# A change to a kernel

A Trainium2 kernel in Tile for eight cores. Each change is traced through the code before it is run; then its result is given, and at the end why.

## The inputs

From the reference program:

~~~python
kernel_name = 'mk_xattn_ffn_d1_seqx_r4_258176'
~~~

The reference program's inputs, by name, type and shape, before any split over the cores:

~~~text
x: bfloat16 [32, 100, 256]
ctx_1024: bfloat16 [32, 361, 256]
L0_xattn_Wq: bfloat16 [256, 256]
L0_xattn_bq: bfloat16 [256]
L0_xattn_Wk: bfloat16 [256, 256]
L0_xattn_bk: bfloat16 [256]
L0_xattn_Wv: bfloat16 [256, 256]
L0_xattn_bv: bfloat16 [256]
L0_xattn_gamma: bfloat16 [256]
L0_xattn_beta: bfloat16 [256]
L0_ffn_ln_g: bfloat16 [256]
L0_ffn_ln_b: bfloat16 [256]
L0_ffn_rW: bfloat16 [256, 8]
L0_ffn_rb: bfloat16 [8]
L0_ffn_W1: bfloat16 [8, 256, 512]
L0_ffn_b1: bfloat16 [8, 512]
L0_ffn_W2: bfloat16 [8, 512, 256]
L0_ffn_b2: bfloat16 [8, 256]
~~~

## The kernel

This version passes the check below.

~~~python
from concourse import mybir
import concourse.bass as bass
from concourse.libnrt import (
    PhysicalAddress,
    get_dma_mask_from_physical,
    logical_to_physical_core_id,
)
F = mybir.ActivationFunctionType
A = mybir.AluOpType
X = mybir.AxisListType.X
BF = mybir.dt.bfloat16
F32 = mybir.dt.float32
I32 = mybir.dt.int32
EPS = 1e-5
NB, SQ, SK, D, H, DH, E, HF = 4, 100, 361, 256, 16, 16, 8, 512
T = NB * SQ
KW = 368
CORES = ("core_a", "core_b", "hbm")
def input_shard_spec():
    return {"x": (CORES, None, None), "ctx_1024": (CORES, None, None)}
def rows(t):
    return t[:].flatten_outer_dims()
def to_rank0(arm):
    rank = arm.logical % 8
    dst = logical_to_physical_core_id(arm.logical - rank, arm.node_id_4 & 1, trn_type="TRN2")
    pa = PhysicalAddress.from_phys(dst)
    assert pa.rid == arm.pa.rid
    masks = []
    for r in range(1, 8):
        src = logical_to_physical_core_id(arm.logical - rank + r, arm.node_id_4 & 1, trn_type="TRN2")
        masks.append(get_dma_mask_from_physical(src, dst))
    incs = sum(bin(m).count("1") for m in masks)
    return rank, pa, masks[rank - 1] if rank else 0, incs
def kernel(tc, ins, outs):
    nc = tc.nc
    with (
        tc.sbuf_pool(name="const", bufs=1) as cp,
        tc.sbuf_pool(name="work", bufs=2) as wk,
        tc.psum_pool(name="ps_st", bufs=2) as ps_st,
        tc.psum_pool(name="ps_mm", bufs=3) as ps_mm,
        tc.psum_pool(name="ps_av", bufs=1) as ps_av,
        tc.manual_schedule(engines={mybir.EngineType.Pool, mybir.EngineType.PE, mybir.EngineType.DVE, mybir.EngineType.Activation, mybir.EngineType.SP}),
    ):
        fast_path(tc, nc, ins, outs, cp, wk, ps_st, ps_mm, ps_av)
def fast_path(tc, nc, ins, outs, cp, wk, ps_st, ps_mm, ps_av):
    x = cp.tile([128, NB, D], BF, name="x")
    xin = rows(ins["x"])
    for b in range(NB):
        n = 4 if b < NB - 1 else 3
        nc.sync.dma_start(out=x[0:32 * n, b, :], in_=bass.AP(tensor=xin.tensor, offset=b * SQ * D, ap=[[25 * D, n], [D, 32], [1, D]]))
    nc.scalar.dma_start(out=x[96:121, NB - 1, :], in_=xin[NB * SQ - 25:NB * SQ, :])
    nc.scalar.dma_start(out=x[121:128, NB - 1, :], in_=xin[0:7, :])
    wn = {}
    for n in ("k", "q", "v"):
        wn[n] = cp.tile([128, 2, D], BF, name="wn" + n)
        nc.scalar.dma_start(out=wn[n][:], in_=ins["L0_xattn_W" + n][:].rearrange("(c p) i -> p c i", p=128))
    cT = [cp.tile([128, 2, KW], BF, name=f"cT{b}") for b in range(NB)]
    starts = [0, SK, 2 * SK, NB * SK - KW]
    ctx = rows(ins["ctx_1024"])
    for b in range(NB):
        nc.sync.dma_start_transpose(out=cT[b][:], in_=ctx[starts[b]:starts[b] + KW, :])
    ones = cp.tile([128, 128], BF, name="ones")
    nc.gpsimd.memset(ones[:], 1.0)
    ident = cp.tile([128, 128], BF, name="ident")
    nc.gpsimd.affine_select(out=ident[:], in_=ones[:], pattern=[[-1, 128]], compare_op=A.is_equal, fill=0.0, base=0, channel_multiplier=1)
    sel = cp.tile([128, 4, 25], BF, name="sel")
    nc.gpsimd.tensor_copy(sel[:], ident[:].rearrange("p (g r) -> p g r", r=32)[:, :, 0:25])
    mh = cp.tile([128, 2 * NB], F32, name="mh")
    nc.gpsimd.memset(mh[:], -0.5)
    mi = cp.tile([128, 4], I32, name="mi")
    nc.gpsimd.iota(mi[:], pattern=[[-16, 4]], base=64, channel_multiplier=1)
    vr = cp.tile([38, 128], BF, name="vr")
    nc.scalar.dma_start(out=vr[32:34, :], in_=ins["L0_xattn_bq"][:].rearrange("(c p) -> c p", p=128))
    nc.scalar.dma_start(out=vr[34:36, :], in_=ins["L0_ffn_ln_g"][:].rearrange("(c p) -> c p", p=128))
    nc.scalar.dma_start(out=vr[36:38, :], in_=ins["L0_ffn_ln_b"][:].rearrange("(c p) -> c p", p=128))
    nc.scalar.dma_start(out=vr[0:32, :], in_=ins["L0_ffn_b1"][:].rearrange("e (c p) -> (e c) p", p=128))
    mi2 = cp.tile([128, 4], I32, name="mi2")
    nc.vector.tensor_scalar(mi2[:], mi[:], 63, None, A.bitwise_and)
    mask = cp.tile([128, 4], F32, name="mask")
    nc.vector.tensor_scalar(mask[:], mi2[:], 16.0, None, A.is_lt)
    mv1 = cp.tile([128, NB, 2], F32, name="mv1")
    rs1 = cp.tile([128, NB], F32, name="rs1")
    dec = cp.tile([128, NB, D], BF, name="dec")
    def ln1(lo, hi):
        for b in range(lo, hi):
            st = wk.tile([128, 6], F32, name="bst")
            nc.vector.bn_stats(st[:], x[:, b, :])
            nc.vector.bn_aggr(mv1[:, b, :], st[:])
        ve1 = wk.tile([128, NB], F32, name="ve1")
        nc.vector.tensor_scalar(ve1[:, lo:hi], mv1[:, lo:hi, 1], EPS, None, A.add)
        nc.gpsimd.tensor_tensor(rs1[:, lo:hi], ve1[:, lo:hi], mh[:, lo:hi], A.pow)
        for b in range(lo, hi):
            nc.vector.tensor_scalar(dec[:, b, :], x[:, b, :], mv1[:, b, 0:1], rs1[:, b:b + 1], A.subtract, A.mult)
    ln1(0, 1)
    bv = cp.tile([128, D], BF, name="bv")
    gam = cp.tile([128, D], BF, name="gam")
    bet = cp.tile([128, D], BF, name="bet")
    rb = cp.tile([SQ, E], BF, name="rb")
    for t, n in ((bv, "L0_xattn_bv"), (bet, "L0_xattn_beta"), (gam, "L0_xattn_gamma"), (rb, "L0_ffn_rb")):
        nc.sync.dma_start(out=t[:], in_=ins[n][:].partition_broadcast(t.shape[0]))
    rW = cp.tile([128, 2, E], BF, name="rW")
    nc.sync.dma_start(out=rW[:], in_=ins["L0_ffn_rW"][:].rearrange("(c p) e -> p c e", p=128))
    b2 = cp.tile([E, D], BF, name="b2")
    nc.sync.dma_start(out=b2[:], in_=ins["L0_ffn_b2"][:, :])
    w1 = [cp.tile([128, 4, 2, HF], BF, name=f"w1{h}") for h in range(2)]
    w2 = [cp.tile([128, 4, 4, D], BF, name=f"w2{h}") for h in range(2)]
    for h in range(2):
        es = slice(4 * h, 4 * h + 4)
        nc.sync.dma_start(out=w1[h][:], in_=ins["L0_ffn_W1"][es].rearrange("e (c p) f -> p e c f", p=128))
        nc.sync.dma_start(out=w2[h][:], in_=ins["L0_ffn_W2"][es].rearrange("e (c p) f -> p e c f", p=128))
    wT = {}
    def wtrans(n, eng):
        wT[n] = cp.tile([128, 2, D], BF, name="wT" + n)
        p = ps_mm.tile([128, 2, D], BF, name="mm")
        for i in range(2):
            for o in range(2):
                nc.tensor.transpose(p[:, i, 128 * o:128 * o + 128], wn[n][:, o, 128 * i:128 * i + 128], ident[:])
        eng(wT[n][:], p[:])
    wtrans("k", nc.scalar.copy)
    vps = ps_mm.tile([128, 38], BF, name="mm")
    nc.tensor.transpose(vps[:], vr[:], ident[0:38, 0:38])
    vT = cp.tile([128, 38], F32, name="vT")
    nc.vector.tensor_copy(vT[:], vps[:])
    b1c = lambda e, c: vT[:, 4 * e + c:4 * e + c + 1]
    bqc = lambda c: vT[:, 32 + c:33 + c]
    lgc = lambda c: vT[:, 34 + c:35 + c]
    lbc = lambda c: vT[:, 36 + c:37 + c]
    wtrans("q", nc.scalar.copy)
    kT = [cp.tile([128, 2, KW], BF, name=f"kT{b}") for b in range(NB)]
    va = [cp.tile([128, 3, H, 32], BF, name=f"va{b}") for b in range(NB)]
    for b in range(NB):
        nc.gpsimd.memset(va[b][:, :, :, DH:32], 0.0)
        nc.gpsimd.memset(va[b][:, :, :, DH:DH + 1], 1.0)
    unit = cp.tile([1, 4, 32], BF, name="unit")
    nc.gpsimd.memset(unit[:], 0.0)
    nc.gpsimd.memset(unit[:, :, DH:DH + 1], 1.0)
    NP = 8
    pts = [cp.tile([128, 3 * 800], BF, name=f"pt{i}") for i in range(NP)]
    io8 = cp.tile([SQ, E], F32, name="io8")
    io8i = cp.tile([SQ, E], I32, name="io8i")
    nc.gpsimd.iota(io8i[:], pattern=[[1, E]], base=0, channel_multiplier=0)
    nc.gpsimd.tensor_copy(io8[:], io8i[:])
    ee = cp.tile([SQ, NB], F32, name="ee")
    nc.gpsimd.memset(ee[:], 2.718281828459045)
    zz = cp.tile([E, 400], BF, name="zz")
    nc.gpsimd.memset(zz[:], 0.0)
    qm = [cp.tile([128, 2, 4, 100 * n], BF, name=f"qm{i}") for i, n in enumerate((1, 3))]
    def qproj(i):
        lo, hi = ((0, 1), (1, 4))[i]
        n = 100 * (hi - lo)
        dps = ps_mm.tile([128, 2, 512], BF, name="mm")
        for b in range(lo, hi):
            for c in range(2):
                nc.tensor.transpose(dps[:, c, (b - lo) * 128:(b - lo + 1) * 128], dec[:, b, 128 * c:128 * c + 128], ident[:])
        dT = cp.tile([128, 2, n], BF, name=f"dT{i}")
        for c in range(2):
            nc.vector.tensor_copy(dT[:, c, :].rearrange("p (g r) -> p g r", r=25), dps[:, c, 0:128 * (hi - lo)].rearrange("p (g r) -> p g r", r=32)[:, :, 0:25])
        for o in range(2):
            qps = ps_mm.tile([128, n], F32, name="mm")
            for c in range(2):
                nc.tensor.matmul(qps[:], wT["q"][:, c, 128 * o:128 * o + 128], dT[:, c, :], start=c == 0, stop=c == 1)
            qs = wk.tile([128, n], BF, name=f"qs{i}")
            nc.scalar.activation(qs[:], qps[:], F.Identity, bias=bqc(o))
            for m in range(4):
                nc.vector.tensor_scalar(qm[i][:, o, m, :], qs[:], mask[:, m:m + 1], None, A.mult)
    def qmask(b, r, o):
        return qm[0][r, o, :, :] if b == 0 else qm[1][r, o, :, (b - 1) * SQ:b * SQ]
    xb = cp.tile([128, NB, D], F32, name="xb")
    x1 = cp.tile([128, NB, D], F32, name="x1")
    mv2 = cp.tile([128, NB, 2], F32, name="mv2")
    mv3 = cp.tile([128, NB, 2], F32, name="mv3")
    rcd = cp.tile([128, NB, H], F32, name="rcd")
    s0 = cp.tile([128, NB, D], BF, name="s0")
    lg = cp.tile([SQ, NB, E], F32, name="lg")
    zT = [cp.tile([128, 2, 2 * SQ], BF, name=f"zT{g}") for g in range(2)]
    def kproj(b):
        for o in range(2):
            kps = ps_mm.tile([128, KW], F32, name="mm")
            for c in range(2):
                nc.tensor.matmul(kps[:], wT["k"][:, c, 128 * o:128 * o + 128], cT[b][:, c, :], start=c == 0, stop=c == 1)
            if b == 0:
                nc.scalar.copy(kT[b][:, o, :], kps[:])
            else:
                nc.vector.tensor_copy(kT[b][:, o, :], kps[:])
    def vproj(b):
        for c3 in range(3):
            vps = ps_mm.tile([128, D], F32, name="mm")
            for c in range(2):
                nc.tensor.matmul(vps[:], cT[b][:, c, 120 * c3:120 * c3 + 128], wT["v"][:, c, :], start=c == 0, stop=c == 1)
            nc.vector.tensor_tensor(va[b][:, c3, :, 0:DH], vps[:].rearrange("p (h d) -> p h d", h=H), bv[:].rearrange("p (h d) -> p h d", h=H), A.add)
        if b == NB - 1:
            nc.gpsimd.memset(va[b][0:KW - SK, 0, :, :], 0.0)
    def krows(b, c3):
        return 120 if c3 < 2 else (121 if b < NB - 1 else 128)
    def scores(b, o):
        pt = pts[(2 * b + o) % NP]
        for c3 in range(3):
            st = ps_st.tile([128, 2, 512], F32, name="st")
            for j in range(2):
                r = slice(64 * j, 64 * j + 64)
                nc.tensor.matmul(st[:, j, 0:400], kT[b][r, o, 120 * c3:120 * c3 + 128], qmask(b, r, o), start=True, stop=True)
            nc.scalar.activation(pt[:, 800 * c3:800 * c3 + 800].rearrange("p (j n) -> p j n", j=2), st[:, :, 0:400], F.Exp)
    def values(b, o, avp):
        pt = pts[(2 * b + o) % NP]
        if o == 0:
            nc.tensor.matmul(avp[:, 4 * SQ:512], unit[:].rearrange("p g c -> p (g c)"), ones[0:1, 0:512 - 4 * SQ], start=True, stop=True)
        for m in range(4):
            for c3 in range(3):
                k = krows(b, c3)
                for j in range(2):
                    g = 2 * o + j
                    c = 800 * c3 + 400 * j + 100 * m
                    nc.tensor.matmul(avp[32 * g:32 * g + 32, SQ * m:SQ * m + SQ], va[b][0:k, c3, 4 * g + m, :], pt[0:k, c:c + SQ], start=c3 == 0, stop=c3 == 2)
    def post(b):
        g, gb = divmod(b, 2)
        avp = avs[b]
        nc.gpsimd.tensor_tensor(xb[:, b, :], x[:, b, :], bet[:], A.add)
        tp = wk.tile([128, H, 32], F32, name="tp")
        nc.vector.transpose(out=tp[:], in_=avp[:].rearrange("p (r j) -> p j r", j=H))
        nc.vector.reciprocal(rcd[:, b, :], tp[:, :, DH])
        yield
        z = wk.tile([128, D], F32, name="z")
        nc.vector.tensor_tensor(z[:].rearrange("q (h d) -> q h d", h=H), tp[:, :, 0:DH], rcd[:, b, :].unsqueeze(2).to_broadcast([128, H, DH]), A.mult)
        r = wk.tile([128, D], F32, name="r")
        nc.vector.tensor_tensor(r[:], z[:], dec[:, b, :], A.add)
        st = wk.tile([128, 6], F32, name="bst")
        nc.vector.bn_stats(st[:], r[:])
        nc.vector.bn_aggr(mv2[:, b, :], st[:])
        ve = wk.tile([128, 1], F32, name="ve")
        nc.vector.tensor_scalar(ve[:], mv2[:, b, 1:2], EPS, None, A.add)
        rs = wk.tile([128, 1], F32, name="rs")
        nc.gpsimd.tensor_tensor(rs[:], ve[:], mh[:, 0:1], A.pow)
        yield
        n = wk.tile([128, D], F32, name="n")
        nc.vector.scalar_tensor_tensor(n[:], r[:], mv2[:, b, 0:1], gam[:], A.subtract, A.mult)
        nc.vector.scalar_tensor_tensor(x1[:, b, :], n[:], rs[:], xb[:, b, :], A.mult, A.add)
        yield
        st = wk.tile([128, 6], F32, name="bst")
        nc.vector.bn_stats(st[:], x1[:, b, :])
        nc.vector.bn_aggr(mv3[:, b, :], st[:])
        ve = wk.tile([128, 2], F32, name="ve3")
        nc.vector.tensor_scalar(ve[:, 0:1], mv3[:, b, 1:2], EPS, None, A.add)
        nc.vector.tensor_scalar(ve[:, 1:2], mv3[:, b, 1:2], 1.0 + EPS, EPS * EPS, A.mult, A.add)
        rs3 = wk.tile([128, 2], F32, name="rs3")
        nc.gpsimd.tensor_tensor(rs3[:], ve[:], mh[:, 0:2], A.pow)
        yield
        zn = wk.tile([128, D], BF, name="zn")
        nc.vector.tensor_scalar(zn[:], x1[:, b, :], mv3[:, b, 0:1], rs3[:, 1:2], A.subtract, A.mult)
        y = wk.tile([128, D], F32, name="y")
        nc.gpsimd.tensor_scalar(y[:], x1[:, b, :], mv3[:, b, 0:1], rs3[:, 0:1], A.subtract, A.mult)
        nc.gpsimd.tensor_tensor(s0[:, b, :], y[:], x1[:, b, :], A.add)
        yield
        zps = ps_mm.tile([128, 2, 128], BF, name="mm")
        for c in range(2):
            nc.tensor.transpose(zps[:, c, :], zn[:, 128 * c:128 * c + 128], ident[:])
        for c in range(2):
            nc.vector.tensor_scalar(zT[g][:, c, gb * SQ:(gb + 1) * SQ].rearrange("p (g r) -> p g r", r=25), zps[:, c, :].rearrange("p (g r) -> p g r", r=32)[:, :, 0:25], lgc(c), lbc(c), A.mult, A.add)
        yield
        lps = ps_mm.tile([SQ, E], F32, name="mm")
        for c in range(2):
            nc.tensor.matmul(lps[:], zT[g][:, c, gb * SQ:(gb + 1) * SQ], rW[:, c, :], start=c == 0, stop=c == 1)
        nc.vector.tensor_tensor(lg[:, b, :], lps[:], rb[:], A.add)
    wb = [cp.tile([128, 2, E, SQ], BF, name=f"wb{g}") for g in range(2)]
    wrT = [cp.tile([E, 2 * SQ], BF, name=f"wrT{g}") for g in range(2)]
    def route(g):
        bs = slice(2 * g, 2 * g + 2)
        m8 = wk.tile([SQ, 2, 8], F32, name="m8")
        ix = wk.tile([SQ, 2, 8], mybir.dt.uint32, name="ix")
        for i in range(2):
            nc.vector.max(m8[:, i, :], lg[:, 2 * g + i, :])
            nc.vector.max_index(ix[:, i, :], m8[:, i, :], lg[:, 2 * g + i, :])
        dl = wk.tile([SQ, 2], F32, name="dl")
        nc.vector.tensor_tensor(dl[:], m8[:, :, 1], m8[:, :, 0], A.subtract)
        e2 = wk.tile([SQ, 2], F32, name="e2")
        nc.gpsimd.tensor_tensor(e2[:], ee[:, 0:2], dl[:], A.pow)
        yield
        ixf = wk.tile([SQ, 2, 2], F32, name="ixf")
        nc.vector.tensor_copy(ixf[:], ix[:, :, 0:2])
        oh = wk.tile([SQ, 2, 2, E], F32, name="oh")
        for k in range(2):
            nc.vector.tensor_tensor(oh[:, k], io8[:].unsqueeze(1).to_broadcast([SQ, 2, E]), ixf[:, :, k:k + 1].to_broadcast([SQ, 2, E]), A.is_equal)
        dn = wk.tile([SQ, 2], F32, name="dn")
        nc.vector.tensor_scalar(dn[:], e2[:], 1.0, 1e-8, A.add, A.max)
        wt = wk.tile([SQ, 2, 2], F32, name="wt")
        nc.vector.reciprocal(wt[:, :, 0], dn[:])
        nc.vector.tensor_tensor(wt[:, :, 1], wt[:, :, 0], e2[:], A.mult)
        for k in range(2):
            nc.vector.tensor_tensor(oh[:, k], oh[:, k], wt[:, :, k:k + 1].to_broadcast([SQ, 2, E]), A.mult)
        wrt = wk.tile([SQ, 2, E], BF, name="wrt")
        nc.vector.tensor_tensor(wrt[:], oh[:, 0], oh[:, 1], A.add)
        yield
        wps = ps_mm.tile([E, 2, SQ], BF, name="mm")
        for i in range(2):
            nc.tensor.transpose(wps[:, i, :], wrt[:, i, :], ident[0:SQ, 0:SQ])
        nc.vector.tensor_copy(wrT[g][:], wps[:].rearrange("e b t -> e (b t)"))
        for i in range(2):
            yield
            for eh in range(2):
                wps = ps_mm.tile([128, 4, SQ], F32, name="mm")
                for e in range(4):
                    ex = 4 * eh + e
                    nc.tensor.matmul(wps[:, e, :], wrt[:, i, ex:ex + 1].to_broadcast([SQ, 128]), ident[0:SQ, 0:SQ], start=True, stop=True)
                (nc.scalar.copy if g == 0 else nc.vector.tensor_copy)(wb[g][:, i, 4 * eh:4 * eh + 4, :], wps[:])
    mine = [cp.tile([SQ, 2, D], BF, name=f"mine{g}") for g in range(2)]
    N = 2 * SQ
    def ffn(g):
        acc = ps_mm.tile([128, 2, N], F32, name="mm")
        nc.tensor.matmul(acc[:], zz[:, 0:128], zz[:], start=True, stop=False, skip_group_check=True)
        for o in range(2):
            nc.tensor.matmul(acc[:, o, :], b2[:, 128 * o:128 * o + 128], wrT[g][:], start=False, stop=False, skip_group_check=True)
        for e in range(E):
            yield
            hp = ps_st.tile([128, 2, 512], F32, name="st")
            hid = wk.tile([128, 4, N], BF, name="hid")
            for f in range(4):
                for c in range(2):
                    nc.tensor.matmul(hp[:, f // 2, N * (f % 2):N * (f % 2) + N], w1[e // 4][:, e % 4, c, 128 * f:128 * f + 128], zT[g][:, c, :], start=c == 0, stop=c == 1)
            for f in range(4):
                nc.scalar.activation(hid[:, f, :], hp[:, f // 2, N * (f % 2):N * (f % 2) + N], F.Gelu, bias=b1c(e, f))
            hw = wk.tile([128, 4, N], BF, name="hw")
            nc.vector.tensor_tensor(hw[:].rearrange("p f (b t) -> p f b t", b=2), hid[:].rearrange("p f (b t) -> p f b t", b=2), wb[g][:, :, e, :].unsqueeze(1).to_broadcast([128, 4, 2, SQ]), A.mult)
            for o in range(2):
                for f in range(4):
                    last = e == E - 1 and f == 3
                    nc.tensor.matmul(acc[:, o, :], w2[e // 4][:, e % 4, f, 128 * o:128 * o + 128], hw[:, f, :], start=False, stop=last, skip_group_check=True)
        yield
        oT = wk.tile([128, 2, N], BF, name="oT")
        nc.vector.tensor_copy(oT[:], acc[:])
        fps = ps_mm.tile([SQ, 2, D], F32, name="mm")
        for i in range(2):
            nc.tensor.matmul(fps[:, i, :], sel[:].rearrange("p g r -> p (g r)"), s0[:, 2 * g + i, :], start=True, stop=False)
            for o in range(2):
                nc.tensor.matmul(fps[:, i, 128 * o:128 * o + 128], oT[:, o, i * SQ:(i + 1) * SQ], ident[:], start=False, stop=o == 1)
        nc.vector.tensor_copy(mine[g][:], fps[:])
    every = [cp.tile([SQ, 8, 2 * D], BF, name=f"every{g}") for g in range(2)]
    out_v = outs[0][:].rearrange("(r g b) q d -> g q r b d", r=8, g=2)
    def exchange():
        with tc.collective(replica_groups=[list(range(8))], shared_outs=[e[:] for e in every], sems=2) as cc:
            for arm in tc.SwitchCoreId([mybir.EngineType.Pool, mybir.EngineType.SP], n=512):
                rank, pa, mask_, incs = to_rank0(arm)
                for g in range(2):
                    if rank:
                        cc.remote_dma(every[g][:, rank, :], mine[g][:].rearrange("q b d -> q (b d)"), remote_sem=cc.sems[g], pid=pa.pnc, routing_id=pa.rid, dma_engine_mask=mask_)
                    else:
                        nc.sync.dma_start(out=out_v[g][:, 0], in_=mine[g][:])
                if rank == 0:
                    cc.wait_entry_barrier(synchronizes=[])
                    for g in range(2):
                        cc.wait_inc(cc.sems[g], incs, acquire=[every[g][:, 1:8, :]])
                        for b in range(2):
                            nc.sync.dma_start(out=out_v[g][:, 1:8, b], in_=every[g][:, 1:8, b * D:(b + 1) * D])
    def run(*gens):
        for gen in gens:
            for _ in gen:
                pass
    def mix(main, side, every_=1):
        n = 0
        for _ in main:
            n += 1
            if n % every_ == 0:
                next(side, None)
    def chain2(gen):
        while True:
            for _ in range(3):
                next(gen, None)
            yield
    def chain(*gens):
        for gen in gens:
            yield from gen
            yield
    avs = {}
    def av(b):
        avs[b] = ps_av.tile([128, 512], F32, name="av")
        values(b, 0, avs[b])
        yield
        values(b, 1, avs[b])
        yield
    qproj(0)
    kproj(0)
    scores(0, 0)
    ln1(1, 4)
    scores(0, 1)
    kproj(1)
    qproj(1)
    wtrans("v", nc.vector.tensor_copy)
    scores(1, 0)
    vproj(0)
    run(av(0))
    scores(1, 1)
    kproj(2)
    vproj(1)
    scores(2, 0)
    p0 = post(0)
    next(p0)
    run(av(1))
    scores(2, 1)
    kproj(3)
    run(p0)
    scores(3, 0)
    vproj(2)
    scores(3, 1)
    vproj(3)
    run(post(1), route(0))
    rest = chain(av(2), post(2), av(3), post(3), route(1))
    mix(ffn(0), chain2(rest))
    run(rest)
    run(ffn(1))
    exchange()
~~~

## The check

Each version is built for the chip and then run in the instruction-level simulator with its race detector on. The run must end, and the outputs must be finite and agree with the reference within bounds. A version can fail by a data race, a semaphore race, a deadlock, NaN or inf, wrong values, a read of memory that it has not written, or a refusal by the build. The simulator fills memory that was never written with NaN and refuses most reads of bytes that still belong to an earlier tile. Tile gives a tile its slot at its first write; tiles of one tag take their slots in the order in which the code first writes them, while other ready work may be reordered; a deadlock over slots is found when the kernel is built.

## Change 1, to the kernel above

~~~diff
--- before.py
+++ after.py
@@ -155,14 +155,19 @@
         dT = cp.tile([128, 2, n], BF, name=f"dT{i}")
         for c in range(2):
             nc.vector.tensor_copy(dT[:, c, :].rearrange("p (g r) -> p g r", r=25), dps[:, c, 0:128 * (hi - lo)].rearrange("p (g r) -> p g r", r=32)[:, :, 0:25])
+        yield
         for o in range(2):
             qps = ps_mm.tile([128, n], F32, name="mm")
             for c in range(2):
                 nc.tensor.matmul(qps[:], wT["q"][:, c, 128 * o:128 * o + 128], dT[:, c, :], start=c == 0, stop=c == 1)
             qs = wk.tile([128, n], BF, name=f"qs{i}")
-            nc.scalar.activation(qs[:], qps[:], F.Identity, bias=bqc(o))
+            if i == 0:
+                nc.scalar.activation(qs[:], qps[:], F.Identity, bias=bqc(o))
+            else:
+                nc.vector.tensor_scalar(qs[:], qps[:], bqc(o), None, A.add)
             for m in range(4):
                 nc.vector.tensor_scalar(qm[i][:, o, m, :], qs[:], mask[:, m:m + 1], None, A.mult)
+            yield
     def qmask(b, r, o):
         return qm[0][r, o, :, :] if b == 0 else qm[1][r, o, :, (b - 1) * SQ:b * SQ]
     xb = cp.tile([128, NB, D], F32, name="xb")
@@ -182,28 +187,32 @@
                 nc.scalar.copy(kT[b][:, o, :], kps[:])
             else:
                 nc.vector.tensor_copy(kT[b][:, o, :], kps[:])
+            yield
     def vproj(b):
         for c3 in range(3):
             vps = ps_mm.tile([128, D], F32, name="mm")
             for c in range(2):
                 nc.tensor.matmul(vps[:], cT[b][:, c, 120 * c3:120 * c3 + 128], wT["v"][:, c, :], start=c == 0, stop=c == 1)
             nc.vector.tensor_tensor(va[b][:, c3, :, 0:DH], vps[:].rearrange("p (h d) -> p h d", h=H), bv[:].rearrange("p (h d) -> p h d", h=H), A.add)
-        if b == NB - 1:
-            nc.gpsimd.memset(va[b][0:KW - SK, 0, :, :], 0.0)
+            if c3 == 0 and b == NB - 1:
+                nc.gpsimd.memset(va[b][0:KW - SK, 0, :, :], 0.0)
+            yield
     def krows(b, c3):
         return 120 if c3 < 2 else (121 if b < NB - 1 else 128)
-    def scores(b, o):
-        pt = pts[(2 * b + o) % NP]
-        for c3 in range(3):
-            st = ps_st.tile([128, 2, 512], F32, name="st")
-            for j in range(2):
-                r = slice(64 * j, 64 * j + 64)
-                nc.tensor.matmul(st[:, j, 0:400], kT[b][r, o, 120 * c3:120 * c3 + 128], qmask(b, r, o), start=True, stop=True)
-            nc.scalar.activation(pt[:, 800 * c3:800 * c3 + 800].rearrange("p (j n) -> p j n", j=2), st[:, :, 0:400], F.Exp)
-    def values(b, o, avp):
-        pt = pts[(2 * b + o) % NP]
+    def score(i):
+        b, o, c3 = i // 6, i // 3 % 2, i % 3
+        pt = pts[2 * b + o]
+        st = ps_st.tile([128, 2, 512], F32, name="st")
+        for j in range(2):
+            r = slice(64 * j, 64 * j + 64)
+            nc.tensor.matmul(st[:, j, 0:400], kT[b][r, o, 120 * c3:120 * c3 + 128], qmask(b, r, o), start=True, stop=True)
+        nc.scalar.activation(pt[:, 800 * c3:800 * c3 + 800].rearrange("p (j n) -> p j n", j=2), st[:, :, 0:400], F.Exp)
+    avs, tps = {}, {}
+    def values(b, o):
         if o == 0:
-            nc.tensor.matmul(avp[:, 4 * SQ:512], unit[:].rearrange("p g c -> p (g c)"), ones[0:1, 0:512 - 4 * SQ], start=True, stop=True)
+            avs[b] = ps_av.tile([128, 512], F32, name="av")
+            nc.tensor.matmul(avs[b][:, 4 * SQ:512], unit[:].rearrange("p g c -> p (g c)"), ones[0:1, 0:512 - 4 * SQ], start=True, stop=True)
+        avp, pt = avs[b], pts[2 * b + o]
         for m in range(4):
             for c3 in range(3):
                 k = krows(b, c3)
@@ -211,13 +220,16 @@
                     g = 2 * o + j
                     c = 800 * c3 + 400 * j + 100 * m
                     nc.tensor.matmul(avp[32 * g:32 * g + 32, SQ * m:SQ * m + SQ], va[b][0:k, c3, 4 * g + m, :], pt[0:k, c:c + SQ], start=c3 == 0, stop=c3 == 2)
+            if m % 2:
+                yield
+        if o:
+            tp = tps[b] = wk.tile([128, H, 32], F32, name="tp")
+            nc.vector.transpose(out=tp[:], in_=avp[:].rearrange("p (r j) -> p j r", j=H))
+            nc.vector.reciprocal(rcd[:, b, :], tp[:, :, DH])
     def post(b):
         g, gb = divmod(b, 2)
-        avp = avs[b]
+        tp = tps[b]
         nc.gpsimd.tensor_tensor(xb[:, b, :], x[:, b, :], bet[:], A.add)
-        tp = wk.tile([128, H, 32], F32, name="tp")
-        nc.vector.transpose(out=tp[:], in_=avp[:].rearrange("p (r j) -> p j r", j=H))
-        nc.vector.reciprocal(rcd[:, b, :], tp[:, :, DH])
         yield
         z = wk.tile([128, D], F32, name="z")
         nc.vector.tensor_tensor(z[:].rearrange("q (h d) -> q h d", h=H), tp[:, :, 0:DH], rcd[:, b, :].unsqueeze(2).to_broadcast([128, H, DH]), A.mult)
@@ -303,29 +315,32 @@
                 (nc.scalar.copy if g == 0 else nc.vector.tensor_copy)(wb[g][:, i, 4 * eh:4 * eh + 4, :], wps[:])
     mine = [cp.tile([SQ, 2, D], BF, name=f"mine{g}") for g in range(2)]
     N = 2 * SQ
-    def ffn(g):
-        acc = ps_mm.tile([128, 2, N], F32, name="mm")
-        nc.tensor.matmul(acc[:], zz[:, 0:128], zz[:], start=True, stop=False, skip_group_check=True)
-        for o in range(2):
-            nc.tensor.matmul(acc[:, o, :], b2[:, 128 * o:128 * o + 128], wrT[g][:], start=False, stop=False, skip_group_check=True)
-        for e in range(E):
-            yield
-            hp = ps_st.tile([128, 2, 512], F32, name="st")
-            hid = wk.tile([128, 4, N], BF, name="hid")
-            for f in range(4):
-                for c in range(2):
-                    nc.tensor.matmul(hp[:, f // 2, N * (f % 2):N * (f % 2) + N], w1[e // 4][:, e % 4, c, 128 * f:128 * f + 128], zT[g][:, c, :], start=c == 0, stop=c == 1)
-            for f in range(4):
-                nc.scalar.activation(hid[:, f, :], hp[:, f // 2, N * (f % 2):N * (f % 2) + N], F.Gelu, bias=b1c(e, f))
-            hw = wk.tile([128, 4, N], BF, name="hw")
-            nc.vector.tensor_tensor(hw[:].rearrange("p f (b t) -> p f b t", b=2), hid[:].rearrange("p f (b t) -> p f b t", b=2), wb[g][:, :, e, :].unsqueeze(1).to_broadcast([128, 4, 2, SQ]), A.mult)
+    accs, hids = {}, {}
+    def up(k):
+        g, e = divmod(k, E)
+        hp = ps_st.tile([128, 2, 512], F32, name="st")
+        hid = wk.tile([128, 4, N], BF, name="hid")
+        for f in range(4):
+            for c in range(2):
+                nc.tensor.matmul(hp[:, f // 2, N * (f % 2):N * (f % 2) + N], w1[e // 4][:, e % 4, c, 128 * f:128 * f + 128], zT[g][:, c, :], start=c == 0, stop=c == 1)
+            nc.scalar.activation(hid[:, f, :], hp[:, f // 2, N * (f % 2):N * (f % 2) + N], F.Gelu, bias=b1c(e, f))
+        hids[k] = hid
+    def down(k):
+        g, e = divmod(k, E)
+        if e == 0:
+            accs[g] = ps_mm.tile([128, 2, N], F32, name="mm")
+            nc.tensor.matmul(accs[g][:], zz[:, 0:128], zz[:], start=True, stop=False, skip_group_check=True)
             for o in range(2):
-                for f in range(4):
-                    last = e == E - 1 and f == 3
-                    nc.tensor.matmul(acc[:, o, :], w2[e // 4][:, e % 4, f, 128 * o:128 * o + 128], hw[:, f, :], start=False, stop=last, skip_group_check=True)
-        yield
+                nc.tensor.matmul(accs[g][:, o, :], b2[:, 128 * o:128 * o + 128], wrT[g][:], start=False, stop=False, skip_group_check=True)
+        hw = wk.tile([128, 4, N], BF, name="hw")
+        nc.vector.tensor_tensor(hw[:].rearrange("p f (b t) -> p f b t", b=2), hids[k][:].rearrange("p f (b t) -> p f b t", b=2), wb[g][:, :, e, :].unsqueeze(1).to_broadcast([128, 4, 2, SQ]), A.mult)
+        for f in range(4):
+            for o in range(2):
+                nc.tensor.matmul(accs[g][:, o, :], w2[e // 4][:, e % 4, f, 128 * o:128 * o + 128], hw[:, f, :], start=False, stop=e == E - 1 and f == 3, skip_group_check=True)
+    def finish(g):
         oT = wk.tile([128, 2, N], BF, name="oT")
-        nc.vector.tensor_copy(oT[:], acc[:])
+        nc.vector.tensor_copy(oT[:], accs[g][:])
+        yield
         fps = ps_mm.tile([SQ, 2, D], F32, name="mm")
         for i in range(2):
             nc.tensor.matmul(fps[:, i, :], sel[:].rearrange("p g r -> p (g r)"), s0[:, 2 * g + i, :], start=True, stop=False)
@@ -353,56 +368,42 @@
         for gen in gens:
             for _ in gen:
                 pass
-    def mix(main, side, every_=1):
-        n = 0
-        for _ in main:
-            n += 1
-            if n % every_ == 0:
-                next(side, None)
-    def chain2(gen):
-        while True:
-            for _ in range(3):
-                next(gen, None)
-            yield
-    def chain(*gens):
-        for gen in gens:
-            yield from gen
-            yield
-    avs = {}
-    def av(b):
-        avs[b] = ps_av.tile([128, 512], F32, name="av")
-        values(b, 0, avs[b])
-        yield
-        values(b, 1, avs[b])
-        yield
-    qproj(0)
-    kproj(0)
-    scores(0, 0)
-    ln1(1, 4)
-    scores(0, 1)
-    kproj(1)
-    qproj(1)
-    wtrans("v", nc.vector.tensor_copy)
-    scores(1, 0)
-    vproj(0)
-    run(av(0))
-    scores(1, 1)
-    kproj(2)
-    vproj(1)
-    scores(2, 0)
-    p0 = post(0)
-    next(p0)
-    run(av(1))
-    scores(2, 1)
-    kproj(3)
-    run(p0)
-    scores(3, 0)
-    vproj(2)
-    scores(3, 1)
-    vproj(3)
-    run(post(1), route(0))
-    rest = chain(av(2), post(2), av(3), post(3), route(1))
-    mix(ffn(0), chain2(rest))
-    run(rest)
-    run(ffn(1))
+    def vtrans():
+        wtrans("v", nc.vector.tensor_copy)
+        ln1(1, 4)
+        yield
+    run(qproj(0), kproj(0))
+    side = [vtrans(), vproj(0), qproj(1), kproj(1), values(0, 0), vproj(1), values(0, 1), kproj(2), values(1, 0), vproj(2), values(1, 1),
+            kproj(3), values(2, 0), vproj(3), values(2, 1)]
+    counts = [1, 2, 2, 2, 2, 2, 2, 2, 2, 2, 2, 2, 2, 2, 2, 2, 2, 2, 2, 2, 2, 2, 2, 2]
+    units = (0 for gen in side for _ in gen)
+    chains = (0 for gen in (post(0), post(1)) for _ in gen)
+    for i in range(24):
+        score(i)
+        for _ in range(counts[i]):
+            next(units, None)
+        if i >= 11:
+            next(chains, None)
+    run(units)
+    up(0)
+    run(chains)
+    r0 = route(0)
+    next(r0)
+    up(1)
+    run(r0)
+    late = (0 for gen in (values(3, 0), post(2), values(3, 1), post(3), route(1)) for _ in gen)
+    for k in range(2 * E):
+        if k == E - 1:
+            run(late)
+        if 1 < k + 1 < 2 * E:
+            up(k + 1)
+        for _ in range(4):
+            next(late, None)
+        down(k)
+        if k == E:
+            f0 = finish(0)
+            next(f0)
+        if k == E + 1:
+            run(f0)
+    run(finish(1))
     exchange()
~~~

### Trace

1. Hunks in order, with what each touches.
   - `qproj`: becomes a generator with a yield after `dT` and one per `o`. For i=1 the bias add moves from ACT to `nc.vector.tensor_scalar(qs[:], qps[:], bqc(o), None, A.add)`. Buffers: mm tag, `qs1`, `qm[1]`.
   - `kproj`, `vproj`: yields per `o` and per `c3`. The `va[3]` memset moves to just after chunk 0.
   - `scores(b, o)` becomes `score(i)`, one `c3` per call. Buffers: st tag, `pts[2*b+o]`.
   - `values`: allocates `av` itself, yields after m=1 and m=3, and now does the `tp` transpose and reciprocal.
   - `post`: takes `tps[b]`.
   - `ffn` is split into `up`, `down`, `finish`. Buffers: st, `hid`, `hw`, mm, `oT`.
   - Driver: `side`, `counts`, `units`, `chains`, `late` replace the straight order.

2. `qproj(1)`, the engine change. `qps` is fp32 in PSUM and the only tensor input; `bqc(o)` is `vT[:, 32+c:33+c]`, a [128,1] fp32 SBUF column written by `nc.vector.tensor_copy(vT[:], vps[:])`. The output is SBUF bf16. The Trainium skill allows VectorE to read PSUM, so the operand is legal, and the value equals Identity with bias.

3. `va[3]` memset. It must follow the chunk-0 add, which writes columns 0:DH of the same rows. In `vproj(3)` at c3=0 the add precedes `if c3 == 0 and b == NB - 1:` in code, so Tile orders the overlapping writes. Closed there.

4. Yields per entry of `side`:
   - `vtrans` 1; `vproj` 3 (one per c3); `qproj(1)` 3 (after `dT`, then o=0 and o=1); `kproj` 2; `values` 2 (m=1, m=3).
   - Cumulative unit numbers: vtrans 1; vproj0 2–4; qproj1 5–7; kproj1 8–9; values(0,0) 10–11; vproj1 12–14; values(0,1) 15–16; kproj2 17–18; values(1,0) 19–20; vproj2 21–23; values(1,1) 24–25; kproj3 26–27; values(2,0) 28–29; vproj3 30–32; values(2,1) 33–34.
   - `counts` is 1 and then 2s, so after `score(i)` and its units, 1 + 2i units have run.

5. Do the scores have their `kT` and `qm`? `score(6)` is the first of b=1, after 11 units; qproj1 ended at 7 and kproj1 at 9. `score(12)` is the first of b=2, after 23 units; kproj2 ended at 18. `score(18)` is the first of b=3, after all 34; kproj3 ended at 27. All closed by the order of `side`.

6. Do the values have their exponentials? `values(b,o)` reads `pt[0:k, c:c + SQ]` with `c = 800 * c3 + 400 * j + 100 * m` for all three c3, so it needs scores 6b+3o to 6b+3o+2.
   - (0,0): needs score 2; unit 10 runs after score 5. Holds.
   - (0,1): needs score 5; unit 15 after score 7. Holds.
   - (1,0): needs score 8; unit 19 after score 9. Holds.
   - (1,1): needs score 11; unit 24 after score 12. Holds.
   - (2,0): needs score 14; 1+2·13 = 27 and 1+2·14 = 29, so unit 28 runs after score 14. Holds with nothing to spare.
   - (2,1): needs score 17; 1+2·15 = 31 and 1+2·16 = 33, so units 32 and 33 run after score 16.
   Unit 33 is therefore m=0 and m=1 of `values(2, 1)`, traced before `score(17)`.

7. Is score 17 really one of its sources? i=17: b = 17//6 = 2, o = 17//3 % 2 = 5 % 2 = 1, c3 = 2, pt = `pts[5]`, columns 1600:2400. Score 16 is c3=1, columns 800:1600. Unit 33 at c3=2 has k = `krows(2, 2)` = 121 and reads `pts[5][0:121, 1600:1700]` for j=0, m=0, then 2000:2100 for j=1, and 1700:1800 and 2100:2200 for m=1.

8. Could anything have written those bytes earlier? `pts` are const-pool tiles `pt0` to `pt7` in a pool with `bufs=1`, one name each. The only writer is the Exp in `score`, and `pts[5]` is the target of scores 15, 16 and 17 alone. No memset covers them.

9. Could reordering save it? The read comes first in code, so the dependency Tile records between it and score 17's Exp is a write after a read: the Exp waits for the matmul. Rows 0:121 of those columns are thus unwritten on every schedule, and the simulator holds NaN there. Since the order is kept by that dependency, this is no data race. The matmul would carry the NaN into `avs[2]`, hence `tp`, `z` and the output.

10. The yields behind step 6, checked again, since one fewer yield before unit 33 would make it worse and one more would cure it. `yield` in `qproj` stands once at function level and once inside `for o`; `vproj`'s is at the level of `if c3 == 0`, inside the loop; `if m % 2:` fires at 1 and 3. A tail after a last yield, such as the `tp` transpose, is run at the start of the following unit and takes no unit of its own. The total of 34 stands.

11. Remaining places. `tp` has two slots: `tps[2]` is written in the tail of `values(2,1)` after score 17, while `post(0)` read `tps[0]` at its second step, after score 12; it is free by code order. `post(1)` starts at i=17 and finds `tps[1]`, set in the tail run with unit 26.

12. `av` has one slot. `values(3,0)` starts in `late`, after the `tp` transpose of b=2 that `run(units)` or an earlier next has traced. Closed.

13. `up`/`down`: `hid` has two slots; `up(k + 1)` is emitted before `down(k)`, so only k and k+1 are alive. `up(8)` reads `zT[1]` at k=7, after `run(late)`. `down(8)` opens `accs[1]` while `accs[0]` is unread, two of three mm slots; `fps` takes the third. `start=True` on `zz` covers each `acc` bank alone. No cycle appears.

14. Weighing. One fault, certain on every schedule: unit 33 reads a third of `pts[5]` before score 17 writes it. The read of unwritten memory is met first; NaN in the result is its consequence, so a report worded as NaN is the nearest alternative. Everything else traced closes. The forecast is a failure by a read of memory never written.

Verdict before the run: it reads memory that it has not written, or goes out of bounds (chance of passing: 4 in 100).

### Result

The version read memory that it had not written, or went out of bounds.

~~~text
concourse.bass_interp.WorkerFailure: Worker process crashed during simulation: 1 (exit code 1), 2 (exit code 1), 3 (exit code 1), 4 (exit code 1), 5 (exit code 1), 6 (exit code 1), 7 (exit code 1), 8 (exit code 1)
Worker 1 raised RuntimeError: Attempt to read data for sbuf tensor pt5_223 (id: 54) accessed memory that's uninitialized
(The other workers' errors are in this exception's `raised`, and on stderr.)
~~~

## Trying a fix

Step 6 finds it and step 8 clears earlier writers: `pt5_223` is `pts[5]`, read by unit 33, the first of `values(2, 1)`, before `score(17)` fills its last third. The repair must hold unit 33 back one score; `counts[16]` is the entry that lets it run early.

~~~diff
--- before.py
+++ after.py
@@ -376,5 +376,5 @@
     side = [vtrans(), vproj(0), qproj(1), kproj(1), values(0, 0), vproj(1), values(0, 1), kproj(2), values(1, 0), vproj(2), values(1, 1),
             kproj(3), values(2, 0), vproj(3), values(2, 1)]
-    counts = [1, 2, 2, 2, 2, 2, 2, 2, 2, 2, 2, 2, 2, 2, 2, 2, 2, 2, 2, 2, 2, 2, 2, 2]
+    counts = [1] + [2] * 15 + [1] + [2] * 7
     units = (0 for gen in side for _ in gen)
     chains = (0 for gen in (post(0), post(1)) for _ in gen)
~~~

After score 16 only 32 units have run, so units 33 and 34 follow score 17. Earlier units keep their places, and `score(18)` still starts after all 34. The tail that sets `tps[2]` stays after score 17, and `post(1)` still finds `tps[1]`. The remaining risk is a fault in `up`, `down` or `finish` that the crash hid; recounting their slots and the 20 yields of `late` shows none, so a pass is likely. Chance of passing: 90 in 100.

The patched version passed the check.

The pass bears out the cause and the forecast, and shows none of the feared later faults; it was not run on a chip. The patch cures the order at its source: unit 33 moves to after `score(17)`, and unit 34 stays there. The tail of `values(2, 1)`, which sets `tps[2]`, moves too, from after `score(17)` to after `score(18)`; its first reader, `post(2)`, comes only in `late`. It gives up the place of unit 33 between scores 16 and 17. The counts of steps 5 and 6 show no other place to mend. The lines of `up`, `down` and `finish` passed as part of the whole and were not tested alone.

## Why change 1 failed

The rule that decides the case is that a matmul's read of a tile, as here, needs an earlier write of the same bytes of that tile; it comes from the check and the message. Before the change, the kernel ran `scores(2, 1)` whole before `av(2)`, so every Exp into that tile came before its first matmul.

On a chip the order of the failing version would let the matmul multiply whatever SBUF held there, so wrong results are to be expected (an inference, not run).

The trace in hindsight. The forecast was right. Step 6 decided it, placing "units 32 and 33" after `score(16)`; steps 7 and 8 hold as well. Step 14 is false in "reads a third of `pts[5]`": unit 33 holds only m = 0 and 1, so the unwritten part is 400 of 2400 columns, a sixth, in 121 rows; unit 34 runs after `score(17)`. The result settles the doubt of step 14 over the wording: the unwritten read is reported before any NaN. The failing run reached the simulator, so the build found no deadlock over the slots of steps 11 to 13. The patched version keeps the rest of the change and passed, which agrees with step 14 that this was the one fault.

To carry over. When whole calls become generators stepped by a fixed count, number every yield and check, for each consumer step, that the last producer step it reads has already been issued; a count that fits the earlier consumers can miss the last one.
